# A change to a kernel

A Trainium2 kernel in raw Bass. Each change is traced through the code before it is run; then its result is given, and at the end why.

## The inputs

From the reference program:

~~~python
kernel_name = 'mk_prb_d2_jaxref_r8_c2f5c0'
~~~

The reference program's inputs, by name, type and shape:

~~~text
L0_attn_x: float32 [4, 512, 256]
L0_attn_wq: float32 [256, 256]
L0_attn_bq: float32 [256]
L0_attn_wk: float32 [256, 256]
L0_attn_bk: float32 [256]
L0_attn_wv: float32 [256, 256]
L0_attn_bv: float32 [256]
L0_attn_wo: float32 [256, 256]
L0_attn_bo: float32 [256]
L0_ffn_router_weight: float32 [32, 256]
L0_ffn_e_bias: float32 [32]
L0_ffn_Wg: float32 [32, 176, 256]
L0_ffn_Wu: float32 [32, 176, 256]
L0_ffn_Wd: float32 [32, 256, 176]
L0_ffn_sWg: float32 [352, 256]
L0_ffn_sWu: float32 [352, 256]
L0_ffn_sWd: float32 [256, 352]
L1_attn_Wq: float32 [16, 256]
L1_attn_Wk: float32 [16, 256]
L1_attn_Wog: float32 [256, 256]
L1_attn_Wig: float32 [256, 256]
L1_attn_g_weight: float32 [256]
L1_ffn_gate_weight: float32 [8, 256]
L1_ffn_gate_w: float32 [8, 176, 256]
L1_ffn_up_w: float32 [8, 176, 256]
L1_ffn_down_w: float32 [8, 256, 176]
L1_ffn_sh_gate_w: float32 [352, 256]
L1_ffn_sh_up_w: float32 [352, 256]
L1_ffn_sh_down_w: float32 [256, 352]
~~~

## The kernel

This version passes the check below. Parts that the changes do not touch are left out, as marked.

~~~python
from contextlib import ExitStack
import numpy as np
import concourse.bass as bass
from concourse import mybir
F32 = mybir.dt.float32
F32R = mybir.dt.float32r
I32 = mybir.dt.int32
U32 = mybir.dt.uint32
ALU = mybir.AluOpType
ACT = mybir.ActivationFunctionType
AX_X = mybir.AxisListType.X
P = 128
D = 256
KD = D // P
BATCH, SEQ = 4, 512
T = BATCH * SEQ
BLK = 512
NBLK = T // BLK
NT = T // P
HT = NT // 2
HEAD = 16
# ... lines 22 to 36 left out
FILLS = SLOTS // (P * FILL_ROWS)
SCATTERS = HT * TOPK0
FILL_DEPTH, SCATTER_DEPTH = 2, 4
W_EARLY = 13
W_CHUNKS = ((0, W_EARLY), (W_EARLY, 19), (19, 26), (26, E0))
W_PIECES = (1, 6, 7, 6)
EXPERT_BYTES = KD * 2 * F0 * 4
NB1 = HT * TOPK1 + E1 - 1
SLOTS1 = NB1 * P
SCATTERS1 = HT * TOPK1
CH = 32
NCH = SEQ // CH
GLA_SCALE = float(HEAD) ** -0.5
QUARTERS = 4
C_ID, C_HEADS, C_CAUSAL, C_NEGL, C_START = 0, P, 2 * P, 3 * P, 4 * P
C_TRI = C_START + SEQ
C_EPS = C_TRI + G1 * G1
C_HSEL = C_EPS + 1
C_THR = C_HSEL + NH
C_PIDX = C_THR + HT
C_ALL = C_PIDX + 1
V_BQ, V_GW, V_ROUTE0 = 0, 2, 4
V_ROUTE1 = V_ROUTE0 + KD * E0
V_ALL = V_ROUTE1 + KD * E1
R_BKV, R_BO, R_EB = 0, 2 * D, 3 * D
R_ALL = R_EB + E0
# ... lines 63 to 69 stand in the diff
OUT_AT = MEAN_AT + NBLK + 1
LAST_STEP = OUT_AT + 4 * NBLK
class Block:
    def __init__(self, layer, half, b, routed):
        self.layer, self.half, self.b, self.routed = layer, half, b, routed
        self.tile, self.part = HT * half + b // 2, b % 2
# ... lines 76 to 83 stand in the diff
    _k.g, _k.n, _k.before, _k.added = _g, len(ROUTED), len(ROUTED), _added
    if _k.routed:
        ROUTED.append(_k)
    elif _k.part == 1:
        _added += 1
ALL_BLOCKS = len(BLOCKS)
LAYER0_BLOCKS = 2 * NB
SHARED1 = 2 * HT
GATHERS = 2 * SCATTERS + 2 * SCATTERS1
PREP_AT = (NB + 9 + SCATTERS * 4 // 5, LAYER0_BLOCKS + 3 + (SCATTERS - 1) * 2 // 5 + 1)
COMBINE_AT = {}
for _n in range(SCATTERS):
    COMBINE_AT.setdefault(NB + 8 + _n * 4 // 5, []).append(_n)
# ... lines 97 to 103 stand in the diff
EXPERT_ROW_AT = (12, 14)
def needed(n):
    return n > 0
def build(nc, x_nat, w_attn, sh_gu, sh_dn, wgu0, wdn0, wgu1, wdn1, sh_gu1, sh_dn1, vecs, rows, consts, w_gla, out):
    with ExitStack() as ctx:
        def sem(name):
            return ctx.enter_context(nc.semaphore(name))
        def f(ap):
            return ap.bitcast(F32)
        banks = ctx.enter_context(nc.psum_tensor("banks", [P, 8, BLK], F32))
        bank = [banks[:, i, :] for i in range(8)]
        def region(start, limit):
            cursor = [start]
            def at(name, shape, dt=F32):
                size = 4
                for n in shape[1:]:
                    size *= n
                t = nc.alloc_sbuf_tensor_at(name, shape, dt, offset=cursor[0])
                cursor[0] += -(-size // 32) * 32
                assert cursor[0] <= limit, (name, cursor[0], limit)
                return t
            return at
        BASE, END = 4224, 229368 // 32 * 32
        XN_AT = BASE
        ACC_AT = XN_AT + 16384
        TOK_AT = ACC_AT + 16384
# ... lines 130 to 137 left out
        acc = main("acc", [P, NT, D])
# ... lines 139 to 186 left out
        w0 = early("w0", [P, KD, 4 * D])
# ... lines 188 to 196 left out
        at_ = early("a_turned", [P, KD, BLK])
# ... lines 198 to 224 left out
        kq = late("kq", [P, KD, 2, BATCH, P])
        q_bd = late("q_bd", [P, NCH, BATCH, CH])
        k_bd = late("k_bd", [P, NCH, BATCH, CH])
        e_bd = late("e_bd", [P, NCH, BATCH, CH])
# ... lines 229 to 231 left out
        x_chunk = late("x_chunk", [P, 2, KD, BATCH, CH])
# ... lines 233 to 240 left out
        w1_raw = free("w1_raw", [P, KD, 2 * HEAD + 2 * D])
        shw1 = free("shw1", [P, 2, KD, 2 * F0])
# ... lines 243 to 260 left out
        gla_in = sem("gla_in")
        wgu1_in = sem("wgu1_in")
        shared1_in = sem("shared1_in")
# ... lines 264 to 292 left out
        kv_biased = sem("kv_biased")
# ... lines 294 to 297 left out
        q_biased = sem("q_biased")
# ... lines 299 to 307 left out
        projected = sem("projected")
        attn_added = sem("attn_added")
# ... lines 310 to 362 left out
        block = ctx.enter_context(nc.Block())
# ... lines 364 to 370 left out
        def _(sp):
            def tokens_in(c):
                sp.dma_start(acc[:, 4 * c:4 * c + 4, :], x_nat[blk(c), :].rearrange("(j p) d -> p j d", p=P))\
                    .then_inc(x_in[c], 16)
            def fill(h):
                rows_ = xg[h].rearrange("(n p r) d -> n p (r d)", p=P, r=FILL_ROWS)
                for n in range(FILLS * h, FILLS * (h + 1)):
                    s = n % FILL_DEPTH
                    if n >= FILL_DEPTH:
                        sp.wait_ge(fill_in[s], 16 * (n // FILL_DEPTH))
                    sp.dma_start(rows_[n - FILLS * h], zeros[:]).then_inc(fill_in[s], 16)
            def experts_in(first, last, c):
                sp.dma_start(wgu[:, first:last], wgu0[:, first:last]).then_inc(w_in[c], 16)
            tokens_in(0)
            sp.dma_start(cst[:], consts).then_inc(const_in, 16)
            tokens_in(1)
            sp.dma_start(vec[:], vecs).then_inc(rows_in, 16)
            sp.dma_start(row[:], rows.partition_broadcast(P)).then_inc(rows_in, 16)
            sp.dma_start(shw[:], sh_gu).then_inc(shared_in, 16)
            tokens_in(2)
            tokens_in(3)
            sp.dma_start(shd[:], sh_dn).then_inc(shared_in, 16)
            sp.wait_ge(zeros_made, 1)
            fill(0)
            sp.dma_start(w0[:], w_attn).then_inc(w0_in, 16)
            experts_in(0, W_EARLY, 0)
            fill(1)
            for h in range(2):
                for first in range(0, NB1, FILL_ROWS):
                    r = min(FILL_ROWS, NB1 - first)
                    sp.dma_start(xg1[h][first * P:(first + r) * P, :].rearrange("(p r) d -> p (r d)", r=r),
                                 zeros[:, 0:r * D]).then_inc(fill1_in, 16)
            def block_rows(k):
                x, y = (xg, xg1)[k.layer], k.n % XB_RING
                if k.b == 0 and k.layer == 0:
                    for s in range(SCATTER_DEPTH):
                        sp.wait_ge(scat_in[s], 16 * of_ring(SCATTERS * (k.half + 1), s, SCATTER_DEPTH))
                elif k.b == 0:
                    sp.wait_ge(scat1_in[k.half], 16 * SCATTERS1)
                if k.n >= XB_RING:
                    sp.wait_ge(x_tp, k.n - XB_RING + 1)
                sp.dma_start(xb[:, y, :], x[k.half][k.b * P:(k.b + 1) * P, :]).then_inc(xb_in[y], 16)
            def down_weights(k):
                s = k.n % WD_RING
                src = (wdn0, wdn1)[k.layer]
                if k.layer == 0:
                    e = sp.value_load(table[0:1, k.half, k.b:k.b + 1], min_val=0, max_val=E0 - 1)
                else:
                    if k.b == 0:
                        sp.wait_ge(table1_done, k.half + 1)
                    e = sp.value_load(table1[0:1, k.half, k.b:k.b + 1], min_val=0, max_val=E1 - 1)
                if k.n >= WD_RING:
                    sp.wait_ge(d_mm, ROUTED[k.n - WD_RING].g + 1)
                sp.dma_start(wd[:, s].rearrange("p a n -> p (a n)"),
                             src[bass.ds(e, 1), :, :].rearrange("a p n -> p (a n)")).then_inc(wd_in[s], 16)
            def block_out(k):
                y = (yg, yg1)[k.layer][k.half]
                sp.wait_ge(y_done, k.n + 1)
                sp.dma_start(y[k.b * P:(k.b + 1) * P, :], yb[:, k.n % YB_RING, :]).then_inc(y_st[k.n % YB_RING], 16)
            sp.wait_ge(sh_dn_mm, NT)
            sp.wait_ge(slots_done, 2)
            sp.wait_ge(table_done, 2)
            for k in BLOCKS[0:4]:
                block_rows(k)
            for k in BLOCKS[0:2]:
                down_weights(k)
            sp.wait_ge(attn_added, NT)
            sp.wait_ge(wk_done, 2)
            for g in range(ALL_BLOCKS + 1):
                if g >= 1 and BLOCKS[g - 1].routed:
                    block_out(BLOCKS[g - 1])
                if g + 2 < ALL_BLOCKS and BLOCKS[g + 2].routed:
                    down_weights(BLOCKS[g + 2])
                if g + 4 < ALL_BLOCKS and BLOCKS[g + 4].routed:
                    block_rows(BLOCKS[g + 4])
# ... lines 446 to 455 stand in the diff
                    sp.dma_start(wgu_1[:, e:e + E1 // 2], wgu1[:, e:e + E1 // 2]).then_inc(wgu1_in, 16)
            for c in range(NBLK):
                sp.wait_ge(y_turned, 2 * c + 2)
                sp.wait_ge(combined, GATHERS if c >= 2 else GATHERS - SCATTERS1)
                sp.dma_start(out[blk(c), :].rearrange("(j p) d -> p j d", p=P), acc[:, 4 * c:4 * c + 4, :])\
                    .then_inc(stored, 16)
            sp.wait_ge(stored, 16 * NBLK)
        @block.gpsimd
        def _(pool):
            v = nc.gpsimd
            v.memset(zeros[:], 0.0).then_inc(zeros_made, 1)
            v.memset(mean_w[:], 1.0 / D)
            v.memset(ones[:], 1.0)
            v.memset(over[:], 1.0)
            v.memset(reset[:], 1.0).then_inc(pool_chain, 1)
            pool.wait_ge(pool_chain, 1)
            v.memset(reset[:, :, 0:1], 0.0).then_inc(const_made, 1)
            v.memset(reset1[:], 1.0).then_inc(pool_chain, 1)
            pool.wait_ge(pool_chain, 2)
            v.memset(reset1[:, :, 0:1], 0.0)
            v.memset(kv[:, :, :, :, P:KVW], 1.0).then_inc(const_made, 1)
            pool.wait_ge(rows_in, 32)
            for c in range(NBLK):
                pool.wait_ge(nat_normed, c + 1)
                x = acc[:, 4 * c:4 * c + 4, :]
                v.tensor_tensor(x, x, row[:, R_BO:R_BO + D].unsqueeze(1).to_broadcast([P, 4, D]), ALU.add)\
                    .then_inc(bo_added, 1)
            def rows_out(h):
# ... lines 484 to 486 left out
                for i in range(SCATTERS):
# ... lines 488 to 494 left out
                    elif i < SCATTERS // 2:
                        pool.wait_ge(sh_dn_mm, 5 + i // 3)
                    else:
                        pool.wait_ge(kv_mm, 1 + (i - SCATTERS // 2) // 2)
                    pool.indirect_dma_start(xg[h], bass.IndirectOffsetOnAxis(ap=slot_idx[:, t, k:k + 1], axis=0),
                                            tok[:, t, :], None).then_inc(scat_in[s], 16)
            def outputs_in(layer, h):
                per, y = (TOPK0, TOPK1)[layer], (yg, yg1)[layer][h]
                idx = (slot_idx, slot_idx1)[layer]
                done = NB * (h + 1) if layer == 0 else LAYER0_BLOCKS + NB1 * (h + 1)
                for s in range(YB_RING):
                    pool.wait_ge(y_st[s], 16 * of_ring(done, s, YB_RING))
                for i in range(HT * per):
                    n = HT * per * h + i + 2 * SCATTERS * layer
                    t, k = HT * h + i // per, i % per
                    if n >= YK_RING:
                        pool.wait_ge(combined, n - YK_RING + 1)
                    pool.indirect_dma_start(yk[:, n % YK_RING, :], None, y,
                                            bass.IndirectOffsetOnAxis(ap=idx[:, t, k:k + 1], axis=0))\
                        .then_inc(yk_in[n % YK_RING], 16)
            def rows_out1(h):
                pool.wait_ge(slots1_done, h + 1)
                pool.wait_ge(fill1_in, 16 * 2 * -(-NB1 // FILL_ROWS))
                for t in range(HT * h, HT * h + HT):
                    for k in range(TOPK1):
                        if h == 0:
                            pool.wait_ge(gu_mm, PREP_AT[0] + PLACE_AT + 3 + TOPK1 * t + k)
                        pool.indirect_dma_start(xg1[h], bass.IndirectOffsetOnAxis(ap=slot_idx1[:, t, k:k + 1], axis=0),
                                                tok[:, t, :], None).then_inc(scat1_in[h], 16)
            rows_out(0)
            rows_out(1)
            outputs_in(0, 0)
# ... lines 527 to 533 stand in the diff
            v.memset(kq[:], 0.0).then_inc(pool_chain, 1)
            pool.wait_ge(pool_chain, 3)
            raw = w1_raw[:, :, 0:2 * HEAD].rearrange("p k (w h) -> p k w h", w=2)
            for b in range(BATCH):
                v.tensor_copy(kq[:, :, :, b, 32 * b:32 * b + HEAD], raw).then_inc(kq_made, 1)
            rows_out1(1)
            outputs_in(1, 0)
            outputs_in(1, 1)
        @block.tensor
        def _(pe):
            eye = cst[:, C_ID:C_ID + P]
            everything = slice(None)
            def to_width(c, k):
                pe.wait_ge(nat_normed, c + 1)
                if c >= 1:
                    pe.wait_ge(normed, 2 * c + k - 1)
                for j in range(4):
                    mm = pe.transpose(bank[6 + k][:, j * P:(j + 1) * P],
                                      tok[:, 4 * c + j, k * P:(k + 1) * P], eye)
                mm.then_inc(width_tp, 1)
            def logits0(h):
                pe.wait_ge(rows_in, 32)
                pe.wait_ge(normed, 4 * h + 4)
                for t in range(HT):
                    for k in range(KD):
                        mm = pe.matmul(bank[7][:, t * E0:(t + 1) * E0],
# ... lines 560 to 613 left out
                    to_width(c, k)
            logits0(0)
            shared_gate(0)
            shared_up(0)
            for t in range(NT):
                if t + 1 < NT:
                    shared_gate(t + 1)
                shared_turn(t)
                if t + 1 < NT:
                    shared_up(t + 1)
                shared_down(t)
                if t == 0:
                    pe.wait_ge(score_done, 1)
                    for c in range(2, NBLK):
                        for k in range(KD):
                            to_width(c, k)
                    logits0(1)
                if t in SLOT_SUMS_AT:
                    slot_sums(SLOT_SUMS_AT.index(t))
                if t in EXPERT_ROW_AT:
                    expert_row(EXPERT_ROW_AT.index(t))
            def kv_product(t):
                b, j = divmod(t, 4)
                if t == 0:
                    pe.wait_ge(w0_in, 16)
# ... lines 639 to 646 stand in the diff
                mm.then_inc(kv_mm, 1)
# ... lines 648 to 653 stand in the diff
                mm.then_inc(q_mm, 1)
            def state_product(b, hb):
                pe.wait_ge(kv_full, b + 1)
                if b >= 1:
                    pe.wait_ge(state_masked, 2 * b)
                for j in range(4):
                    mm = pe.matmul(bank[4][:, hb * KVW:hb * KVW + P + 1], kv[:, b % 2, j, hb, 0:P],
                                   kv[:, b % 2, j, 2 + hb, 0:P + 1], start=j == 0, stop=j == 3,
                                   skip_group_check=True)
                mm.then_inc(state_mm, 1)
            def ratio_product(t):
                b, j = divmod(t, 4)
                pe.wait_ge(state_masked, 2 * b + 2)
                pe.wait_ge(q_full, b + 1)
                if t >= 1:
                    pe.wait_ge(attn_nat, t)
                else:
                    pe.wait_ge(sh_added, NT)
                for hb in range(2):
                    mm = pe.matmul(bank[5][:, hb * SW:(hb + 1) * SW], qf[:, b % 2, hb, j * P:(j + 1) * P],
                                   state[:, hb, :], start=True, stop=True, skip_group_check=True)
                mm.then_inc(ratio_mm, 1)
            def attn_turn(b, k):
                pe.wait_ge(attn_nat, 4 * b + 4)
                if b >= 1:
                    pe.wait_ge(attn_turned, 2 * (b - 1) + k + 1)
                elif k == 0:
                    pe.wait_ge(table_done, 2)
                for j in range(4):
                    mm = pe.transpose(bank[6 + k][:, j * P:(j + 1) * P], a_nat[:, j, k * P:(k + 1) * P], eye)
                mm.then_inc(attn_tp, 1)
            def out_product(t):
# ... lines 686 to 696 stand in the diff
                pe.wait_ge(xb_in[k.n % XB_RING], 16 * (k.n // XB_RING + 1))
                if k.n >= 1:
                    pe.wait_ge(xt_done, k.n)
                for c in range(KD):
                    mm = pe.transpose(bank[4][:, c * P:(c + 1) * P], xb[:, k.n % XB_RING, c * P:(c + 1) * P], eye)
                mm.then_inc(x_tp, 1)
            expert = [None, None]
            def block_expert(k):
                if k.layer == 0:
                    expert[k.g % 2] = pe.value_load(table[0:1, k.half, k.b:k.b + 1], min_val=0, max_val=E0 - 1)
                elif k.routed:
                    if k.b == 0:
                        pe.wait_ge(table1_done, k.half + 1)
                    expert[k.g % 2] = pe.value_load(table1[0:1, k.half, k.b:k.b + 1], min_val=0, max_val=E1 - 1)
            def block_up(k, c):
                if c == 0:
                    if k.g >= 2:
                        pe.wait_ge(hid_done, k.g - 1)
                    if k.routed:
                        pe.wait_ge(xt_done, k.n + 1)
                if k.layer == 0:
                    if c == 0:
                        for part, (first, _) in enumerate(W_CHUNKS):
                            if k.g == first:
                                pe.wait_ge(w_in[part], 16 * W_PIECES[part])
                    rows_ = xt[:, k.n % 2, c, :]
                    weights = wgu[:, bass.ds(expert[k.g % 2], 1), c, :].rearrange("p a n -> p (a n)")
                elif k.routed:
                    if c == 0 and k.b == 0:
                        pe.wait_ge(wgu1_in, 32)
                    rows_ = xt[:, k.n % 2, c, :]
# ... lines 728 to 734 stand in the diff
                mm = pe.matmul(bank[2 + k.g % 2][:, 0:2 * F0], rows_, weights,
                               start=c == 0, stop=c == 1, skip_group_check=True)
                if c == 1:
                    mm.then_inc(gu_mm, 1)
            def block_hidden_turn(k):
                pe.wait_ge(hid_done, k.g + 1)
                if k.g >= 1:
                    pe.wait_ge(ht_done, k.g)
                for c in range(2):
                    mm = pe.transpose(bank[6][0:FH, c * P:(c + 1) * P], hb_[:, k.g % 2, c * FH:(c + 1) * FH], eye)
                mm.then_inc(ht_tp, 1)
            def block_down(k):
                pe.wait_ge(ht_done, k.g + 1)
                start = k.routed or k.part == 0
                if k.routed:
                    pe.wait_ge(wd_in[k.n % WD_RING], 16 * (k.n // WD_RING + 1))
                if start and k.before:
                    pe.wait_ge(y_done, k.before)
                if start and k.added:
                    pe.wait_ge(sh1_added, k.added)
                for c in range(2):
                    weights = wd[:, k.n % WD_RING, c, :] if k.routed else shd1[:, k.part, c, :]
                    mm = pe.matmul(bank[7][:, 0:D], ht[:, k.g % 2, c, :], weights, start=start and c == 0,
                                   stop=c == 1 and (k.routed or k.part == 1), skip_group_check=True)
                mm.then_inc(d_mm, 1)
            for b in range(BATCH + 1):
                if b < BATCH:
                    kv_product(4 * b)
                    kv_product(4 * b + 1)
                for j in range(4):
                    if b < BATCH and j < 2:
# ... lines 766 to 768 left out
                if b < BATCH:
# ... lines 770 to 774 left out
                if b < BATCH:
# ... lines 776 to 781 left out
            def prepare(h, n, end):
# ... lines 783 to 797 left out
                elif n == LOGITS_AT:
# ... lines 799 to 806 left out
                elif n == PLACE_AT:
# ... lines 808 to 814 left out
                elif n == TABLE_AT:
                    pe.wait_ge(expert1_done, h + 1)
                    pe.matmul(side[0:1, 2 * P:2 * P + NB1], e_col1[:, h, :], cst[:, C_ID:C_ID + NB1],
                              start=True, stop=True, skip_group_check=True).then_inc(table1_mm, 1)
            def recurrence_product(w):
                pe.wait_ge(normed1, 2 * QUARTERS)
                pe.wait_ge(kq_made, BATCH)
                for b in range(BATCH):
# ... lines 823 to 862 left out
            def gate_product(c, m):
# ... lines 864 to 868 left out
                for k in range(KD):
                    pe.matmul(bank[m][:], w1_raw[:, k, 2 * HEAD + D + m * P:2 * HEAD + D + (m + 1) * P],
                              xn[:, k, blk(c)], start=k == 0, stop=False, skip_group_check=True)
                for k in range(KD):
                    mm = pe.matmul(bank[m][:], w1_raw[:, k, 2 * HEAD + m * P:2 * HEAD + (m + 1) * P],
# ... lines 874 to 886 left out
            def recur(n, end):
# ... lines 888 to 890 left out
                elif KQ_AT <= n < KQ_AT + 2:
                    recurrence_product(n - KQ_AT)
                elif CHUNKS_AT <= n < MEAN_AT:
                    chunk_front(n - CHUNKS_AT)
                elif MEAN_AT <= n < MEAN_AT + NBLK:
                    mean_square(n - MEAN_AT)
                elif OUT_AT <= n < LAST_STEP:
                    c, part = divmod(n - OUT_AT, 4)
                    if part < 2:
                        gate_product(c, part)
                    else:
                        output_turn(c, part - 2)
# ... lines 903 to 906 left out
            block_turn(BLOCKS[0])
            block_turn(BLOCKS[1])
            block_expert(BLOCKS[0])
            block_expert(BLOCKS[1])
            block_up(BLOCKS[0], 0)
            block_up(BLOCKS[0], 1)
            for g in range(END_AT):
                nxt = BLOCKS[g + 1] if g + 1 < ALL_BLOCKS else None
                if nxt:
                    block_up(nxt, 0)
                if g < ALL_BLOCKS:
                    block_hidden_turn(BLOCKS[g])
                if nxt:
                    block_up(nxt, 1)
                if g + 2 < ALL_BLOCKS:
                    block_expert(BLOCKS[g + 2])
                if g + 2 < ALL_BLOCKS and BLOCKS[g + 2].routed:
                    block_turn(BLOCKS[g + 2])
                steps(g, 0)
                if g < ALL_BLOCKS:
                    block_down(BLOCKS[g])
                steps(g, 1)
        @block.scalar
        def _(act):
# ... lines 931 to 975 left out
            def query_bias(b, m):
# ... lines 977 to 980 left out
                v.activation(qf[:, b % 2, m, :], bank[2 + m], ACT.Identity, bias=vec[:, V_BQ + m:V_BQ + m + 1])\
                    .then_inc(q_biased, 1)
# ... lines 983 to 986 left out
            def attn_out(b, k):
# ... lines 988 to 990 left out
                v.copy(at_[:, k, :], bank[6 + k]).then_inc(attn_turned, 1)
            for b in range(BATCH + 1):
                if b < BATCH:
# ... lines 994 to 1015 left out
            def prepare(h, n, end):
# ... lines 1017 to 1022 left out
                elif WIDTH_AT <= n < LOGITS_AT:
# ... lines 1024 to 1027 left out
                elif n == ROUTE_AT:
# ... lines 1029 to 1036 left out
            def o_out(i):
                act.wait_ge(o_mm, i + 1)
                for m in range(KD):
                    cp = v.copy(o_t[:, m, :].rearrange("p (b c s) -> p c b s", b=BATCH, s=CH)[:, i],
                                bank[1][:, m * P:(m + 1) * P].rearrange("p (b s) -> p b s", b=BATCH))
# ... lines 1042 to 1047 left out
            def recur(n, end):
# ... lines 1049 to 1053 left out
                elif n == KQ_AT:
                    act.wait_ge(gla_kq_mm, 1)
                    v.activation(rec_q[:], bank[0][:], ACT.Silu).then_inc(gla_act, 1)
                elif n == KQ_AT + 1:
# ... lines 1058 to 1061 left out
                elif CHUNKS_AT <= n < MEAN_AT:
                    chunk_act(n - CHUNKS_AT)
                elif n == MEAN_AT + NBLK:
                    act.wait_ge(ms_mm, NBLK)
                    v.activation(rms[:], bank[0][:, 0:NT], ACT.Sqrt, bias=eps).then_inc(rms_std, 1)
                elif OUT_AT <= n < LAST_STEP and (n - OUT_AT) % 4 < 2:
# ... lines 1068 to 1076 left out
            block_turned(BLOCKS[0])
            block_turned(BLOCKS[1])
            block_silu(BLOCKS[0])
            for g in range(END_AT):
                if g + 1 < ALL_BLOCKS:
                    block_silu(BLOCKS[g + 1])
                if g + 2 < ALL_BLOCKS and BLOCKS[g + 2].routed:
                    block_turned(BLOCKS[g + 2])
                steps(g, 0)
                if g < ALL_BLOCKS and BLOCKS[g].routed:
                    block_result(BLOCKS[g])
                steps(g, 1)
        @block.vector
        def _(dve):
# ... lines 1091 to 1096 left out
            def stats(tiles):
                for t in tiles:
                    last = v.bn_stats(bn[:, t, :], acc[:, t, :])
# ... lines 1100 to 1103 left out
            def normalise(t, out):
                return v.tensor_scalar(out, acc[:, t, :], mean_var[:, t, 0:1], rstd[:, t:t + 1],
# ... lines 1106 to 1115 left out
            def route0(h, piece):
# ... lines 1117 to 1120 left out
                if piece == 0:
                    dve.wait_ge(score_done, h + 1)
                    eb = row[:, R_EB:R_EB + E0].unsqueeze(1).to_broadcast([P, HT, E0])
                    link(v.tensor_tensor(pk, scr, eb, ALU.add))
# ... lines 1125 to 1133 left out
                    link(v.tensor_tensor(gr, one, two, ALU.add))
                elif piece == 1:
# ... lines 1136 to 1142 left out
                elif piece == 2:
# ... lines 1144 to 1147 left out
                elif piece == 3:
# ... lines 1149 to 1151 left out
                elif piece == 4:
# ... lines 1153 to 1155 left out
                elif piece == 5:
                    link(v.tensor_tensor(rp, chosen, scr, ALU.mult))
                    link(v.tensor_reduce(total[:, :, 0], rp, AX_X, ALU.add))
                elif piece == 6:
                    link(v.tensor_scalar(total, total, 1e-20, None, ALU.add))
# ... lines 1161 to 1163 left out
            def choose(h):
# ... lines 1165 to 1171 left out
                v.tensor_tensor_scan(upto[:].rearrange("p e t -> p (e t)"), reset[:].rearrange("p e t -> p (e t)"),
                                     mask[:, h].rearrange("p e t -> p (e t)"), 0.0, ALU.mult, ALU.add)\
                    .then_inc(upto_done, 1)
            def place(h):
# ... lines 1176 to 1181 left out
                link(v.tensor_reduce(nb, over[:], AX_X, ALU.add))
                link(v.tensor_tensor_scan(end, ones[:, 0:E0], nb, 0.0, ALU.mult, ALU.add))
                link(v.tensor_tensor(base, end, nb, ALU.subtract))
                link(v.tensor_scalar(base, base, float(P), 1.0, ALU.mult, ALU.add))
                link(v.tensor_tensor(slot[:, h], bank[7][:, 0:D].rearrange("p (t e) -> p t e", e=E0),
                                     base.unsqueeze(1).to_broadcast([P, HT, E0]), ALU.add))
# ... lines 1188 to 1191 left out
                v.tensor_scalar(slot_idx[:, tiles], top_slot[:, tiles], -1.0, None, ALU.add).then_inc(slots_done, 1)
            def block_experts(h):
                link(v.tensor_scalar(is_end[:, h], ends[:, h], cst[:, C_PIDX:C_PIDX + 1], None, ALU.is_le))
                link(v.tensor_reduce(e_col[:, h], is_end[:, h], AX_X, ALU.add))
# ... lines 1196 to 1199 left out
            def slot_weights(h):
# ... lines 1201 to 1205 left out
                ins = v.tensor_reduce(wk[:, tiles], wk_eq[:], AX_X, ALU.add)
# ... lines 1207 to 1232 left out
            def shared_add(t):
                dve.wait_ge(sh_dn_mm, t + 1)
                dve.wait_ge(bo_added, t // 4 + 1)
                v.tensor_tensor(acc[:, t, :], bank[5 + t % 2][:, 0:D], acc[:, t, :], ALU.add)\
# ... lines 1237 to 1254 left out
            def kv_bias(t):
# ... lines 1256 to 1259 left out
                v.tensor_tensor(kv[:, b % 2, j, :, 0:P], bank[j % 2].rearrange("p (g n) -> p g n", n=P),
                                row[:, R_BKV:R_BKV + 2 * D].rearrange("p (g n) -> p g n", n=P), ALU.add)\
                    .then_inc(kv_biased, 1)
                dve.wait_ge(kv_biased, t + 1)
                v.tensor_scalar(kvx[:, j, :].rearrange("p (g n) -> p g n", n=P), kv[:, b % 2, j, 0:2, 0:P],
                                0.0, None, ALU.min).then_inc(kv_min, 1)
            def query_min(b, m):
                u = 2 * b + m
                dve.wait_ge(q_biased, u + 1)
                v.tensor_scalar(qx[:, m, :], qf[:, b % 2, m, :], 0.0, None, ALU.min).then_inc(q_min, 1)
            def elu_plus_one(values, exps):
                return v.scalar_tensor_tensor(out=values, in0=values, scalar=0.0, in1=exps,
                                              op0=ALU.max, op1=ALU.add)
            def keys_full(b):
                dve.wait_ge(kv_exped, b + 1)
                for g in range(2):
                    last = elu_plus_one(kv[:, b % 2, :, g, 0:P], kvx[:, :, g * P:(g + 1) * P])
                last.then_inc(kv_full, 1)
            def queries_full(b):
                dve.wait_ge(q_exped, b + 1)
                elu_plus_one(qf[:, b % 2], qx[:]).then_inc(q_full, 1)
            def mask_state(b, hb):
                dve.wait_ge(state_mm, 2 * b + 2)
                if b >= 1:
                    dve.wait_ge(ratio_mm, 4 * b)
                own_ = bank[4][:, hb * KVW:hb * KVW + P + 1]
                v.tensor_tensor(state[:, hb, 0:P], own_[:, 0:P], cst[:, C_HEADS:C_HEADS + P], ALU.mult)
                v.tensor_scalar(state[:, hb, P:SW], cst[:, C_HSEL:C_HSEL + NH], own_[:, P:P + 1], None,
                                ALU.mult).then_inc(state_masked, 1)
            def ratio(t):
                both = bank[5][:, 0:2 * SW].rearrange("p (a n) -> p a n", a=2)
                dve.wait_ge(ratio_mm, t + 1)
                link(v.tensor_scalar(inv[:], both[:, :, P:SW], TINY, None, ALU.add))
                link(v.reciprocal(inv[:], inv[:]))
                if t >= 4:
                    dve.wait_ge(attn_tp, t // 4 * 2)
                v.tensor_tensor(a_nat[:, t % 4].rearrange("p (a h e) -> p a h e", a=2, h=NH),
                                both[:, :, 0:P].rearrange("p a (h e) -> p a h e", h=NH),
# ... lines 1298 to 1304 stand in the diff
                    kv_bias(4 * b + 1)
                for j in range(4):
                    if b < BATCH and j < 2:
                        kv_bias(4 * b + 2 + j)
                    if b >= 1:
                        ratio(4 * (b - 1) + j)
                if b < BATCH:
                    query_min(b, 0)
                    query_min(b, 1)
                    keys_full(b)
                    queries_full(b)
                    mask_state(b, 0)
                    mask_state(b, 1)
                if b >= 1:
                    for j in range(4):
                        attn_add(4 * (b - 1) + j)
                if b < 2:
                    slot_weights(b)
            def block_hidden_turned(k):
                dve.wait_ge(ht_tp, k.g + 1)
                if k.g >= 2:
                    dve.wait_ge(d_mm, k.g - 1)
                v.tensor_copy(ht[:, k.g % 2].rearrange("p c n -> p (c n)"), bank[6][0:FH, 0:D]).then_inc(ht_done, 1)
            def block_hidden(k):
                dve.wait_ge(sg_done, k.g + 1)
                if k.g >= 2:
# ... lines 1331 to 1333 left out
            def block_shared(k):
                dve.wait_ge(d_mm, k.g + 1)
                v.tensor_tensor(acc[:, k.tile, :], bank[7][:, 0:D], acc[:, k.tile, :], ALU.add).then_inc(sh1_added, 1)
            def combine(n):
                layer = int(n >= 2 * SCATTERS)
                t, k = divmod(n - 2 * SCATTERS * layer, (TOPK0, TOPK1)[layer])
# ... lines 1340 to 1342 left out
                v.scalar_tensor_tensor(out=acc[:, t, :], in0=yk[:, n % YK_RING, :],
                                       scalar=(wk, wk1)[layer][:, t, k:k + 1], in1=acc[:, t, :],
                                       op0=ALU.mult, op1=ALU.add).then_inc(combined, 1)
# ... lines 1346 to 1351 left out
                return tuple(wide1[:, a, 0:HT * n * n].rearrange("p (t a b) -> p t a b", t=HT, a=n) for a in range(2))
            def group_order(gr):
                a, b = wide(G1)
                mine = gr.unsqueeze(3).to_broadcast([P, HT, G1, G1])
                other = gr.unsqueeze(2).to_broadcast([P, HT, G1, G1])
                tri = cst[:, C_TRI:C_TRI + G1 * G1].rearrange("p (a b) -> p a b", b=G1).unsqueeze(1)\
                    .to_broadcast([P, HT, G1, G1])
                v.tensor_tensor(a, other, mine, ALU.is_gt)
                link(v.tensor_tensor(b, other, mine, ALU.is_equal))
                link(v.tensor_tensor(b, b, tri, ALU.mult))
                link(v.tensor_tensor(a, a, b, ALU.add))
            def route1(h, n):
                tiles = slice(HT * h, HT * h + HT)
                w8, ex, total, masked = score1[:, tiles], pick1[:, tiles], tot1[:, tiles], rep1[:, tiles]
                two = ex.rearrange("p t (g e) -> p t g e", g=G1)
                gr, best, rest = group1[:, tiles], top1[:, tiles], rank1[:, tiles]
                if n == LOGITS_AT:
                    dve.wait_ge(logits1_done, h + 1)
                    link(v.tensor_copy(w8, bank[5][:, 0:HT * E1].rearrange("p (t e) -> p t e", e=E1)))
                    link(v.tensor_reduce(total[:, :, 0], w8, AX_X, ALU.max))
                    v.tensor_tensor(w8, w8, total.to_broadcast([P, HT, E1]), ALU.subtract).then_inc(score1_done, 1)
                elif n == ROUTE_AT:
                    dve.wait_ge(softmax_exp, h + 1)
                    link(v.tensor_reduce(total[:, :, 0], ex, AX_X, ALU.add))
                    link(v.reciprocal(total, total))
                    link(v.tensor_tensor(ex, ex, total.to_broadcast([P, HT, E1]), ALU.mult))
# ... lines 1378 to 1398 stand in the diff
                    link(v.tensor_tensor(chosen, rest, masked, ALU.not_equal))
                    v.tensor_tensor_scan(upto1[:].rearrange("p e t -> p (e t)"),
                                         reset1[:].rearrange("p e t -> p (e t)"),
                                         mask1[:].rearrange("p e t -> p (e t)"), 0.0, ALU.mult, ALU.add)\
                        .then_inc(upto1_done, 1)
                elif n == PLACE_AT:
                    chosen = mask1[:].rearrange("p e t -> p t e")
                    dve.wait_ge(slot1_mm, h + 1)
                    link(v.tensor_tensor(over1[:], bank[5][:, P:P + E1].unsqueeze(2).to_broadcast([P, E1, HT]),
                                         cst[:, C_THR:C_THR + HT].unsqueeze(1).to_broadcast([P, E1, HT]), ALU.is_gt))
                    link(v.tensor_reduce(n_blocks1[:], over1[:], AX_X, ALU.add))
                    link(v.tensor_tensor_scan(ends1[:], ones[:, 0:E1], n_blocks1[:], 0.0, ALU.mult, ALU.add))
                    link(v.tensor_tensor(bases1[:], ends1[:], n_blocks1[:], ALU.subtract))
                    link(v.tensor_scalar(bases1[:], bases1[:], float(P), 1.0, ALU.mult, ALU.add))
                    link(v.tensor_tensor(slot1[:], bank[5][:, 0:HT * E1].rearrange("p (t e) -> p t e", e=E1),
                                         bases1[:].unsqueeze(1).to_broadcast([P, HT, E1]), ALU.add))
                    link(v.tensor_tensor(slot1[:], slot1[:], chosen, ALU.mult))
                    for t in range(HT):
                        m = v.max(top_slot1[:, HT * h + t, :], slot1[:, t, :])
                    link(m)
                    v.tensor_scalar(slot_idx1[:, tiles], top_slot1[:, tiles, 0:TOPK1], -1.0, None, ALU.add)\
                        .then_inc(slots1_done, 1)
                elif n == PLACE_AT + 1:
                    link(v.tensor_scalar(is_end1[:], ends1[:], cst[:, C_PIDX:C_PIDX + 1], None, ALU.is_le))
                    link(v.tensor_reduce(e_col1[:, h], is_end1[:], AX_X, ALU.add))
                    v.tensor_scalar(e_col1[:, h], e_col1[:, h], float(E1 - 1), None, ALU.min)\
                        .then_inc(expert1_done, 1)
                elif n == TABLE_AT:
                    dve.wait_ge(table1_mm, h + 1)
                    v.tensor_copy(table1[0:1, h, 0:NB1], bank[5][0:1, 2 * P:2 * P + NB1]).then_inc(table1_done, 1)
# ... lines 1429 to 1433 left out
                    v.tensor_reduce(wk1[:, tiles], wk1_eq[:], AX_X, ALU.add).then_inc(wk1_done, 1)
# ... lines 1435 to 1448 left out
            def decays(part):
# ... lines 1450 to 1452 left out
                if part == 0:
# ... lines 1454 to 1456 left out
                    link(v.tensor_tensor_scan(run[:], decay, first, 0.0, ALU.mult, ALU.add))
                elif part == 1:
                    link(v.reciprocal(first[:, 0:h], run[:, 0:h]))
                elif part == 2:
                    link(v.reciprocal(first[:, h:SEQ], run[:, h:SEQ]))
                elif part == 3:
# ... lines 1463 to 1469 left out
                else:
                    dve.wait_ge(decays_done, 1)
                    dve.wait_ge(bd_clear, 1)
                    for b in range(2 * (part - 4), 2 * (part - 4) + 2):
# ... lines 1474 to 1476 left out
                    if part == 5:
                        cp.then_inc(gla_ready, 1)
            def chunk_values(i):
                if i >= 2:
                    dve.wait_ge(v_tp, i - 1)
                v.tensor_copy(x_chunk[:, i % 2], xn[:].rearrange("p k (b c s) -> p c k b s", b=BATCH, s=CH)[:, i])\
# ... lines 1483 to 1489 left out
            def chunk_state(i):
# ... lines 1491 to 1494 left out
                v.scalar_tensor_tensor(out=s_st[:, (i + 1) % 2, :], in0=s_st[:, i % 2, :],
                                       scalar=run[:, (i + 1) * CH - 1:(i + 1) * CH], in1=bank[0][:, 0:D],
                                       op0=ALU.mult, op1=ALU.add).then_inc(s_done, 1)
            def output(c, m):
# ... lines 1499 to 1501 left out
                elif c >= 2:
# ... lines 1503 to 1506 left out
            def output_add(c, a):
                dve.wait_ge(y1_tp, 2 * c + a + 1)
                for j in range(2):
                    t = 4 * c + 2 * a + j
                    last = v.scalar_tensor_tensor(out=acc[:, t, :], in0=bank[5][:, j * D:(j + 1) * D],
                                                  scalar=rms[:, t:t + 1], in1=acc[:, t, :],
                                                  op0=ALU.mult, op1=ALU.add)
                last.then_inc(y_turned, 1)
            def recur(n, end):
# ... lines 1516 to 1528 left out
                if OUT_AT <= n < LAST_STEP:
                    c, part = divmod(n - OUT_AT, 4)
                    if part < 2:
                        output(c, part)
                    else:
                        output_add(c, part - 2)
# ... lines 1535 to 1538 left out
            block_hidden(BLOCKS[0])
            for g in range(END_AT):
                if g < ALL_BLOCKS:
                    block_hidden_turned(BLOCKS[g])
                if g + 1 < ALL_BLOCKS:
                    block_hidden(BLOCKS[g + 1])
                steps(g, 0)
                for n in COMBINE_AT.get(g, ()):
                    combine(n)
                if g < ALL_BLOCKS and not BLOCKS[g].routed and BLOCKS[g].part == 1:
                    block_shared(BLOCKS[g])
# ... lines 1550 to 1580 left out
def kernel(**inputs):
# ... lines 1582 to 1592 left out
    data = {
# ... lines 1594 to 1601 left out
        "sh_gu1": _gate_up(*halves),
# ... lines 1603 to 1606 left out
        "w_gla": _by_partition(np.concatenate([a[f"L1_attn_{n}"].T for n in ("Wq", "Wk", "Wog", "Wig")], axis=1)),
# ... lines 1608 to 1617 left out
    return np.ascontiguousarray(got).reshape(BATCH, SEQ, D)
~~~

## The check

Each version is built for the chip and then run in the instruction-level simulator with its race detector on. The run must end, and the outputs must be finite and agree with the reference within bounds. A version can fail by a data race, a semaphore race, a deadlock, NaN or inf, wrong values, a read of memory that it has not written, or a refusal by the build. The simulator fills memory that was never written with NaN and refuses most reads of bytes that still belong to an earlier tile.

## Change 1, to the kernel above

~~~diff
--- before.py
+++ after.py
@@ -63,7 +63,7 @@
 KVW = P + 2
 SW = P + NH
 STD_AT, WIDTH_AT, LOGITS_AT, ROUTE_AT = 0, 2, 6, 7
-PLACE_AT = ROUTE_AT + 6
+PLACE_AT = ROUTE_AT + 4
 TABLE_AT = PLACE_AT + 2
 KQ_AT, DECAY_AT, CHUNKS_AT = 0, 2, 8
 MEAN_AT = CHUNKS_AT + NCH
@@ -76,8 +76,10 @@
         self.g = self.n = self.before = self.added = 0
 BLOCKS = [Block(0, _h, _b, True) for _h in range(2) for _b in range(NB)]
 BLOCKS += [Block(1, 0, _b, False) for _b in range(2 * HT)] + [Block(1, 0, _b, True) for _b in range(NB1)]
-BLOCKS += [Block(1, 1, _b, False) for _b in range(HT)] + [Block(1, 1, _b, True) for _b in range(NB1)]
-BLOCKS += [Block(1, 1, _b, False) for _b in range(HT, 2 * HT)]
+SHARED_LAST = 4
+BLOCKS += [Block(1, 1, _b, False) for _b in range(2 * HT - SHARED_LAST)]
+BLOCKS += [Block(1, 1, _b, True) for _b in range(NB1)]
+BLOCKS += [Block(1, 1, _b, False) for _b in range(2 * HT - SHARED_LAST, 2 * HT)]
 ROUTED = []
 _added = 0
 for _g, _k in enumerate(BLOCKS):
@@ -97,7 +99,7 @@
     COMBINE_AT.setdefault(LAYER0_BLOCKS + 3 + _n * 2 // 5, []).append(SCATTERS + _n)
 for _n in range(SCATTERS1):
     COMBINE_AT.setdefault(PREP_AT[1] + TABLE_AT + 8 + _n * 2 // 3, []).append(2 * SCATTERS + _n)
-    COMBINE_AT.setdefault(ALL_BLOCKS - HT + 3 + _n * 2 // 5, []).append(2 * SCATTERS + SCATTERS1 + _n)
+    COMBINE_AT.setdefault(ALL_BLOCKS - SHARED_LAST + 3 + _n * 2 // 5, []).append(2 * SCATTERS + SCATTERS1 + _n)
 RECUR_AT = PREP_AT[1] + LOGITS_AT + 2
 END_AT = max(RECUR_AT + LAST_STEP, max(COMBINE_AT) + 1)
 SLOT_SUMS_AT = (2, 9)
@@ -446,10 +448,14 @@
                 if W_EARLY + g < E0:
                     e = W_EARLY + g
                     experts_in(e, e + 1, next(c for c, (_, last) in enumerate(W_CHUNKS) if e < last))
-                if g == 16:
-                    sp.dma_start(shw1[:], sh_gu1).then_inc(shared1_in, 16)
+                if g in (32, 38):
+                    part = (32, 38).index(g)
+                    sp.dma_start(shw1[:, part], sh_gu1[:, part]).then_inc(shared1_in, 16)
+                if g == 44:
                     sp.dma_start(shd1[:], sh_dn1).then_inc(shared1_in, 16)
-                    sp.dma_start(w1_raw[:], w_gla).then_inc(gla_in, 16)
+                if g in (50, 56):
+                    k = (50, 56).index(g)
+                    sp.dma_start(w1_raw[:, k], w_gla[:, k]).then_inc(gla_in, 16)
                 if g in (NB + 68, NB + 74):
                     e = E1 // 2 * (NB + 68, NB + 74).index(g)
                     sp.wait_ge(gu_mm, NB + 64)
@@ -527,7 +533,7 @@
             rows_out1(0)
             outputs_in(0, 1)
             pool.wait_ge(gu_mm, LAYER0_BLOCKS)
-            pool.wait_ge(gla_in, 16)
+            pool.wait_ge(gla_in, 32)
             for z in (q_bd, k_bd, e_bd):
                 v.memset(z[:], 0.0)
             v.memset(s_st[:, 0, :], 0.0).then_inc(bd_clear, 1)
@@ -639,8 +645,6 @@
                     pe.wait_ge(sh_hid, NT)
                 if t >= 2:
                     pe.wait_ge(kv_biased, t - 1)
-                if b >= 2 and j < 2:
-                    pe.wait_ge(attn_added, 4 * (b - 2) + 3 + j)
                 for k in range(KD):
                     mm = pe.matmul(bank[j % 2][:], xn[:, k, t * P:(t + 1) * P], w0[:, k, D:3 * D],
                                    start=k == 0, stop=k == 1)
@@ -648,6 +652,8 @@
             def query_product(b, m):
                 if b >= 1:
                     pe.wait_ge(q_biased, 2 * (b - 1) + m + 1)
+                if b >= 2:
+                    pe.wait_ge(attn_added, 4 * (b - 2) + 3 + m)
                 for k in range(KD):
                     mm = pe.matmul(bank[2 + m][:], w0[:, k, m * P:(m + 1) * P], xn[:, k, blk(b)],
                                    start=k == 0, stop=k == 1)
@@ -686,11 +692,11 @@
                 b, j = divmod(t, 4)
                 pe.wait_ge(attn_turned, 2 * b + 2)
                 if j < 2:
-                    pe.wait_ge(kv_biased, min(4 * b + 8, NT))
+                    pe.wait_ge(q_biased, min(2 * (b + 1) + j + 1, 2 * BATCH))
                 if t >= 2:
                     pe.wait_ge(attn_added, t - 1)
                 for k in range(KD):
-                    mm = pe.matmul(bank[j % 2][:, 0:D], at_[:, k, j * P:(j + 1) * P], w0[:, k, 3 * D:4 * D],
+                    mm = pe.matmul(bank[2 + j % 2][:, 0:D], at_[:, k, j * P:(j + 1) * P], w0[:, k, 3 * D:4 * D],
                                    start=k == 0, stop=k == 1)
                 mm.then_inc(projected, 1)
             def block_turn(k):
@@ -728,7 +734,7 @@
                     weights = wgu_1[:, bass.ds(expert[k.g % 2], 1), c, :].rearrange("p a n -> p (a n)")
                 else:
                     if c == 0 and k.b == 0:
-                        pe.wait_ge(shared1_in, 32)
+                        pe.wait_ge(shared1_in, 48)
                         pe.wait_ge(normed1, QUARTERS * (k.half + 1))
                     rows_ = xn[:, c, k.tile * P:(k.tile + 1) * P]
                     weights = shw1[:, k.part, c, :]
@@ -1298,7 +1304,7 @@
                                 inv[:].unsqueeze(3).to_broadcast([P, 2, NH, HEAD]), ALU.mult).then_inc(attn_nat, 1)
             def attn_add(t):
                 dve.wait_ge(projected, t + 1)
-                v.tensor_tensor(acc[:, t, :], bank[t % 2][:, 0:D], acc[:, t, :], ALU.add).then_inc(attn_added, 1)
+                v.tensor_tensor(acc[:, t, :], bank[2 + t % 2][:, 0:D], acc[:, t, :], ALU.add).then_inc(attn_added, 1)
             for b in range(BATCH + 1):
                 if b < BATCH:
                     kv_bias(4 * b)
@@ -1378,21 +1384,19 @@
                     link(v.tensor_tensor(gr, two[:, :, :, 0], two[:, :, :, 1], ALU.max))
                 elif n == ROUTE_AT + 1:
                     group_order(gr)
-                elif n == ROUTE_AT + 2:
                     link(v.tensor_reduce(rest[:, :, 0:G1], wide(G1)[0], AX_X, ALU.add))
                     link(v.tensor_scalar(gr, rest[:, :, 0:G1], float(TOPG1), None, ALU.is_lt))
                     link(v.tensor_tensor(masked.rearrange("p t (g e) -> p t g e", g=G1), two,
                                          gr.unsqueeze(3).to_broadcast([P, HT, G1, E1 // G1]), ALU.mult))
-                elif n == ROUTE_AT + 3:
+                elif n == ROUTE_AT + 2:
                     for t in range(HT):
                         last = v.max(best[:, t, :], masked[:, t, :])
                     link(last)
                     link(v.memset(best[:, :, TOPK1:8], 3e38))
-                elif n == ROUTE_AT + 4:
                     for t in range(HT):
                         last = v.match_replace(rest[:, t, :], best[:, t, :], masked[:, t, :], -3e38)
                     link(last)
-                elif n == ROUTE_AT + 5:
+                elif n == ROUTE_AT + 3:
                     chosen = mask1[:].rearrange("p e t -> p t e")
                     if h:
                         dve.wait_ge(slot1_mm, h)
~~~

### Trace

1. Diff in order.
- `PLACE_AT` goes from 13 to 11, `TABLE_AT` from 15 to 13. Layer 1's first combines move 2 steps earlier.
- In half 1, 12 shared blocks come first, then NB1 routed, then 4 shared (before: 8 / NB1 / 8). The last combines start at `ALL_BLOCKS - 4 + 3`.
- SP: `shw1` goes in two DMAs at g = 32, 38, `shd1` at 44, `w1_raw` in two at 50, 56. `shared1_in` totals 48, `gla_in` totals 32.
- Pool waits `gla_in` 32; PE waits `shared1_in` 48.
- `kv_product` loses its `attn_added` wait; `query_product` gains one.
- `out_product` and `attn_add` move from banks 0/1 to banks 2/3; the `kv_biased` wait becomes a `q_biased` wait.
- `route1` pieces merge from six steps into four.

2. DMA counts. Do partial counts occur? `shared1_in` gets 16 x 3 and the printed wait is 48; `gla_in` gets 16 x 2 and the wait is 32. Both ask for everything, so the sum is unambiguous, as the Trainium skill asks when it says that only the full increment means the data landed. The slices `shw1[:, part]` and `w1_raw[:, k]` cover sizes 2 and KD = 2 in full. The last issue, g = 56, lies inside layer 0 provided that `LAYER0_BLOCKS` exceeds it (NB is in lines left out). Other waits on `gla_in`, if any, are in lines left out.

3. `route1`. Is a result read before it exists? `group_order` ends with `link(v.tensor_tensor(a, a, b, ALU.add))`, and the reduce over `wide(G1)[0]` follows in the same step. `link(v.memset(best[:, :, TOPK1:8], 3e38))` precedes `match_replace`. `chosen` at ROUTE_AT+3 = 10 increments `upto1_done`; PLACE_AT = 11 waits `slot1_mm`. DVE order of pieces is the old one, with the links kept. PE's own branch at `n == PLACE_AT` is in lines left out; it moves with the constant.

4. Block order. Split 12 is even, so `part == 0` and `part == 1` stay adjacent and the accumulation in bank 7 is never split by a routed block. `k.half + 1` gives `normed1` >= 8 at half 1's b = 0; those normalisations are steps of `PREP_AT[1]`, before the half. The last routed block is g = ALL-5; the first final combine is at g = ALL-1, the same distance of 4 as before (ALL-9 and ALL-5). The earlier layer 1 combines must not precede half 0's last routed block, g = LAYER0+16+NB1-1. TOPK1 and E1 are left out, so the margin of the 2 steps taken away cannot be formed.

5. `query_product` against old projections in banks 2/3. At b = 2, m = 0 it waits `attn_added` >= 3; batch 0's tiles in bank 2 are 0 and 2, and tile 2 is the third addition. At m = 1 it waits 4, which covers tile 3 in bank 3. At b = 3 the waits are 7 and 8, covering tiles 6 and 7. The constants are exact.

6. `out_product` against query reads. Batch 0, j = 0 waits `q_biased` >= 3, j = 1 waits 4: ACT has read both banks for batch 1. Batch 2 waits 7 and 8; batch 3 waits min(9, 8) = 8. For j = 2, 3, `attn_added >= t-1` covers the tile two earlier. Could these waits form a cycle? DVE runs `query_min(b, ...)` and `queries_full(b)` before `attn_add(4*(b-1)+j)`, so the queries of b already had to precede the later projections of b-1. PE's exact lines 766 to 781 are left out, but no printed line makes a cycle.

7. `kv_product` without its wait. Banks 0/1 now belong to kv alone here. For t >= 2, `kv_biased >= t-1` means that tile t-2, the previous user of the bank, has been read. That closes it.

8. Who next writes banks 2/3 after the last projection? Last trips: `out_product(14)` writes bank 2 after `attn_added` >= 13; `out_product(15)` writes bank 3 after `attn_added` >= 14. DVE then does `attn_add(14)`, reading `bank[2]`, raising the count to 15, and `attn_add(15)`, reading `bank[3]`, raising it to 16.
PE goes on, through step definitions, to `block_turn(BLOCKS[0])`, `block_turn(BLOCKS[1])`, `block_expert` twice, then `block_up(BLOCKS[0], 0)`. The latter writes `bank[2 + k.g % 2][:, 0:2 * F0]`, which is bank 2 for g = 0.
Its waits: `hid_done` only for g >= 2; `xt_done >= 1`; for g = 0, `w_in[0] >= 16`. None names `attn_added`.

9. Does `xt_done` carry the order indirectly? It follows ACT's `block_turned(BLOCKS[0])`, which takes bank 4's transposes. `block_turn` waits `xb_in` and, for n >= 1, `xt_done`. `xb_in` for BLOCKS[0:4] comes from SP's `block_rows`, issued before SP's `sp.wait_ge(attn_added, NT)`, so that SP wait does not cover it. `w_in[0]` comes from `experts_in(0, W_EARLY, 0)`, also early. ACT's last attention work is `attn_out(3, k)`, upstream of the projections. The table read by `block_expert` belongs to an earlier stage. So the printed chain proves only `attn_added` >= 14 when bank 2 is overwritten. The body of `block_turned` and lines 903 to 906 are left out; a wait there is not shown.

10. Bank 3: `block_up(BLOCKS[1], 0)`, at g = 0, has `xt_done >= 2` and no `hid_done` wait, since g = 1 < 2. `attn_add(15)` has no printed order with it either. In the earlier version the projections used banks 0/1, which no early expert block writes, and banks 2/3 were last read by `query_bias(3, m)`, ordered through `q_biased`, `q_full` and the ratios. The move took away that separation. The Trainium skill's PSUM page states that a TensorE write and a VectorE read of one bank and quadrant at once are a collision which hardware does not arbitrate, so an ordering semaphore is needed; here the columns 0:D and 0:2*F0 overlap as well.

11. Could timing hide it? Two pairs of transposes and an ACT copy stand between `out_product(15)` and `block_up(0)`, so the addition of tile 14 probably ends first in practice and values would be right. A duration is no order, though, and the check runs a race detector.

12. Weighing. The DMA counts, the routing merge, the shared split and the steady-state bank handover close on printed lines. The handover at the end of attention does not: PE's first expert products into banks 2 and 3 against DVE's `attn_add(14)` and `attn_add(15)`. The margin of the earlier combines is a lesser doubt. Forecast: the race detector reports an unordered PSUM access on bank 2, or else bank 3, unless a left-out line waits on `attn_added`.

Verdict before the run: it fails with a data race (chance of passing: 27 in 100).

### Result

The version failed with a data race.

~~~text
PsumBankConflict: PSUM bank conflict (core 0): PE WRITE(banks) and the earlier DVE READ(banks) both use PSUM bank 2, partitions 0-31, and nothing orders them: the earlier instruction is DVE instruction #363 and engine PE is only synchronized with DVE instructions through #362.
Prior Instruction I-19978 : DVE TensorTensor wait:S[projected]>=15 out=[dt.float32@acc_50_set+3584:[[4096, 128], [1, 256]]] in=[dt.float32@banks_set+1024:[[4096, 128], [1, 256]], dt.float32@acc_50_set+3584:[[4096, 128], [1, 256]]] op=AluOpType.add  update:S[attn_added]++1
Current Instruction I-6926 :  PE Matmult out=[dt.float32@banks_set+1024:[[4096, 128], [1, 352]]] in=[dt.float32@wgu_52_set:R[PE_tmp_6924][[22528, 128], [1, 352]], dt.float32@xt_89_set:[[512, 128], [1, 128]]] start_tensor_calc=True stop_tensor_calc=False tile_size=(128, 128) tile_position=(0, 0) 
~~~

## Trying a fix

Steps 8 to 10 found this fault. DVE #363 is `attn_add(14)`, reading bank 2; PE's wait reaches only #362, and its 352-column product is `block_up(BLOCKS[0], 0)`. Bank 3 repeats it with `attn_add(15)` and `BLOCKS[1]`. Both first products need a wait, for 15 and 16 on `attn_added`.

~~~diff
--- before.py
+++ after.py
@@ -719,4 +719,6 @@
                     if k.g >= 2:
                         pe.wait_ge(hid_done, k.g - 1)
+                    else:
+                        pe.wait_ge(attn_added, NT - 1 + k.g)
                     if k.routed:
                         pe.wait_ge(xt_done, k.n + 1)
~~~

Blocks 0 and 1 now wait for 15 and 16, so `attn_add(14)` leaves bank 2 and `attn_add(15)` leaves bank 3 before PE overwrites them. Both additions depend only on projections already issued, so the waits bring no cycle. Later blocks keep `hid_done`. The risk is a second fault behind the first, chiefly the layer 1 combines moved two steps earlier, whose margin rests on constants left out. Chance of passing: 84 in 100.

The patched version failed with a data race.

~~~text
RaceCondition: Single-core race (core 0)
READ(acc_50) without proper synchronization with prior op WRITE(acc_50) which is DVE instruction #1304, but this READ is only synchronized with DVE instructions through #1303.
Prior Instruction I-22510 : DVE TensorScalarPtr wait:S[y1_tp]>=5 out=[dt.float32@acc_50_set+2048:[[4096, 128], [1, 256]]] in=[dt.float32@banks_set+2560:[[4096, 128], [1, 256]], dt.float32@rms_87_set+8:[[16, 128], [1, 1]], dt.float32@acc_50_set+2048:[[4096, 128], [1, 256]]] op0=AluOpType.mult reverse0=False op1=AluOpType.add reverse1=False apply_transpose=False is_tensor_scalar_addr=False is_scalar_tensor_tensor=True is_tensor_tensor_scan=False negate_second_output=False 
[cut]
~~~

### A second try, on top of the first

The bank conflict is gone, and a fault that it hid now shows. DVE #1304 waits `y1_tp` for 5, so it is the first write of `output_add(2, 0)`, on tile 8 (offset 2048). The text is cut before the reader. The store of that chunk waits `y_turned` for 6, which covers #1304; the likely reader is DVE's own `combine` of tile 8, ordered only through #1303. The change moved the last combines to `ALL_BLOCKS - SHARED_LAST + 3`, so they now likely follow the output additions closely, and no printed line of `combine` waits `y_turned`. The repair must order the two read-modify-writes of `acc`, in whichever order they are issued. Moving the combines back would put them before their routed results. Each side therefore waits for the other's updates already issued.

~~~diff
--- before.py
+++ after.py
@@ -1343,7 +1343,11 @@
                 dve.wait_ge(d_mm, k.g + 1)
                 v.tensor_tensor(acc[:, k.tile, :], bank[7][:, 0:D], acc[:, k.tile, :], ALU.add).then_inc(sh1_added, 1)
+            issued = [0, 0]
             def combine(n):
                 layer = int(n >= 2 * SCATTERS)
                 t, k = divmod(n - 2 * SCATTERS * layer, (TOPK0, TOPK1)[layer])
+                if issued[0]:
+                    dve.wait_ge(y_turned, issued[0])
+                issued[1] += 1
                 dve.wait_ge(yk_in[n % YK_RING], 16 * (n // YK_RING + 1))
                 if n:
@@ -1513,4 +1517,6 @@
             def output_add(c, a):
                 dve.wait_ge(y1_tp, 2 * c + a + 1)
+                if issued[1]:
+                    dve.wait_ge(combined, issued[1])
                 for j in range(2):
                     t = 4 * c + 2 * a + j
@@ -1519,4 +1525,5 @@
                                                   op0=ALU.mult, op1=ALU.add)
                 last.then_inc(y_turned, 1)
+                issued[0] += 1
             def recur(n, end):
                 if end == 0:
~~~

A `combine` after `output_add(2, 0)` now waits for at least 5 on `y_turned`; the increment sits on tile 9's addition, behind #1304 in DVE order. The other direction waits on `combined`. Both counts name only increments that DVE has already issued, so no deadlock can come from them. What remains open is the cut reader, which may be another instruction, and any further race between moved steps. Chance of passing: 77 in 100.

The patched version passed the check.

The run confirms both repairs in the simulator; the patched version was not run on a chip. Waits of 15 and 16 are exact. The `issued` counts order more than needed: they ignore tiles, and no run tested the `combined` direction alone. The reader was guessed; the pass supports the guess, since the second patch adds waits only between `combine` and `output_add`. "Before their routed results" overstates: at ALL_BLOCKS - 5, `combine` would share the last routed block's step and may wait there. The change stays whole.

## Why change 1 failed

Two rules decide the case. The first is the rule that step 10 cites: TensorE writing a bank and quadrant that VectorE reads collides without arbitration. Before the change the projections used banks 0/1, and the last readers of banks 2/3 were the `query_bias` activations, ordered through `q_biased`, `q_full` and `ratio_product`. A chip that overlapped the moved accesses would raise an error or read wrong data; whether it would is not run.

The second is that VectorE's program order does not complete a write before a later read. The Trainium skill's VectorE page says that the drain does not make a same-engine read after write safe, though one intervening operation removed the stale read in its measurement. Tile 9's addition stands behind tile 8's, so a stale value on a chip is less certain than the race report. Before the change the last combines began at `ALL_BLOCKS - HT + 3`; that their other place kept the pair ordered is likely but rests on lines left out.

The trace in hindsight. The forecast was right about the reported fault. Steps 8 and 9 decided it and hold. Left-out lines carried part of it: step 9 could not see `block_turned`, and step 4's claim that the `normed1` normalisations come "before the half" was a guess. Step 11's timing is a guess too, not run.

The first result settles step 9: no left-out wait orders the pair. Step 10's bank 3 race was not reported, but the same printed lines support it, and the wait for 16 at g = 1 covers it.

Step 4 measured the last combines against the last routed block only, and did not compare them with `output_add`, which also updates `acc`. The second race lay there, if the cut reader is `combine`. Step 12 was therefore wrong to count the shared split as closed on printed lines: the split is what moved the last combines. The patched version passed with the layer 1 combines 2 steps earlier, so the lesser doubt about their margin is answered for this check.

To carry over. When a product moves to other PSUM banks, find the next phase's first writer of those banks and check that it is ordered after the last reader, by its own wait or by an earlier one, since in-loop waits such as `attn_added >= t - 1` leave the last tiles uncovered. When a step constant moves a VectorE update such as `combine`, compare its new place with each other update of the same bytes, on the same engine too, and check that a wait or an explicit drain orders the two.
